# A change to a kernel

A Trainium2 kernel in raw Bass. Each change is traced through the code before it is run; then its result is given, and at the end why.

## The inputs

The reference program's inputs, by name, type and shape:

~~~text
x: float32 [16, 256, 512]
ctx_2048: float32 [16, 256, 512]
L0_attn_Wq: float32 [512, 512]
L0_attn_bq: float32 [512]
L0_attn_Wk: float32 [512, 512]
L0_attn_bk: float32 [512]
L0_attn_Wv: float32 [512, 512]
L0_attn_bv: float32 [512]
L0_attn_Wo: float32 [512, 512]
L0_attn_bo: float32 [512]
L0_attn_slopes: float32 [16]
L0_xattn_ssm_kernel: float32 [32, 512]
L0_xattn_D: float32 [32]
L0_ffn_router_gate: float32 [8, 512]
L0_ffn_expert_gate_up: float32 [8, 512, 512]
L0_ffn_expert_down: float32 [8, 256, 512]
~~~

## The kernel

This version passes the check below. Parts that the changes do not touch are left out, as marked.

~~~python
from contextlib import ExitStack
import concourse.bass as bass
from concourse import mybir
F32 = mybir.dt.float32
F32R = mybir.dt.float32r
BF16 = mybir.dt.bfloat16
I32 = mybir.dt.int32
U32 = mybir.dt.uint32
ALU = mybir.AluOpType
ACT = mybir.ActivationFunctionType
AX_X = mybir.AxisListType.X
P = 128
# ... lines 13 to 17 left out
def wait_apart(engine, semaphore, value, passed):
    engine.wait_ge(semaphore, value)
    engine.sem_inc(passed, 1)
def reciprocal_sqrt(pool, out, variance, var_eps, scratch, step, count, done, passed):
    pool.tensor_scalar(var_eps, variance, EPS, None, ALU.add).then_inc(step, 1)
    wait_apart(pool, step, count + 1, passed)
    pool.tensor_scalar(out.bitcast(I32), var_eps.bitcast(I32), -0.5, RSQRT_MAGIC, ALU.mult, ALU.add).then_inc(step, 1)
    n = 2
    for i in range(NEWTON_STEPS):
        wait_apart(pool, step, count + n, passed)
        pool.tensor_tensor(scratch, var_eps, out, ALU.mult).then_inc(step, 1)
        wait_apart(pool, step, count + (n + 1), passed)
        pool.tensor_tensor(scratch, scratch, out, ALU.mult).then_inc(step, 1)
        wait_apart(pool, step, count + (n + 2), passed)
        pool.tensor_scalar(scratch, scratch, -0.5, 1.5, ALU.mult, ALU.add).then_inc(step, 1)
        wait_apart(pool, step, count + (n + 3), passed)
        last = pool.tensor_tensor(out, out, scratch, ALU.mult)
# ... lines 35 to 38 left out
def build_decoder(nc, x, ctx_t, wq_t, bq, wk_t, bk, wv_t, bv, wo_t, bo, slopes,
                  ssm_kernel, ssm_d, router_t, gate_up, down, out):
    B, T, E = x.shape
    H = slopes.shape[0]
    DH = E // H
    TT = T // P
    EC = E // P
    NT = B * TT
    HPC = P // DH
    Q_SCALE = DH ** -0.5
    SH = ssm_kernel.shape[0]
    SD = T // SH
    NE = router_t.shape[1]
    FI = down.shape[1]
# ... lines 53 to 55 left out
    with ExitStack() as whole:
        def sem(name):
            return whole.enter_context(nc.semaphore(name))
        def sbuf(name, shape, dt=F32, scope=whole):
            return scope.enter_context(nc.sbuf_tensor(name, shape, dt))
        def psum(name, shape, scope):
            return scope.enter_context(nc.psum_tensor(name, shape, F32))
        passed = sem("passed")
        ident = sbuf("ident", [P, P])
        all_stats = sbuf("all_stats", [P, NT, 6])
        all_moments = sbuf("all_moments", [P, NT, 2])
        all_rstd = sbuf("all_rstd", [P, NT])
        var_eps = sbuf("var_eps", [P, NT])
# ... lines 69 to 79 stand in the diff
        ctx_view = ctx_t.rearrange("(m p) n -> p m n", p=P)
        x1_rows = nc.dram_tensor("x1_rows", [B * T, E], F32)
        x1_tiles = x1_rows.rearrange("(n p) e -> p n e", p=P)
        kernel_pad = nc.dram_tensor("kernel_pad", [SH, P + E], F32)
        N_TOK = B * T
        TOP = 2
        N_TILES = TOP * N_TOK // P + NE
        TOKEN, BACK, SCORE, PAIR_ROW = 0, 1, 2, 4
        NO_ROW = 1.0e6
        TABLE_ROWS = NE * N_TOK + NE * P
        row_table = nc.dram_tensor("row_table", [TABLE_ROWS, PAIR_ROW], F32)
        xn_rows = nc.dram_tensor("xn_rows", [N_TOK, E], F32)
        with ExitStack() as scope:
            def sb(name, shape, dt=F32):
                return sbuf(name, shape, dt, scope)
            WEIGHT_BUFS = 2
# ... lines 96 to 106 stand in the diff
            moments = sb("moments", [P, TT, 2])
            rstd = sb("rstd", [P, TT])
            x_mid = [sb(f"x_mid{i}", [P, TT, E]) for i in range(2)]
            wo = [sb(f"wo_{part}", [P, EC, E], F32R) for part in ("hi", "lo")]
            bq_col = sb("bq_col", [P, EC])
            bk_col = sb("bk_col", [P, EC])
            bv_row = sb("bv_row", [P, E])
# ... lines 114 to 139 stand in the diff
            stack_load = [sem(f"stack_load{r}") for r in range(HPC)]
            w_load = [sem(f"w_in_load{i}") for i in range(WEIGHT_BUFS)]
            w_hi_ready = sem("w_hi_ready")
            w_ready = sem("w_ready")
            small_load = sem("small_load")
            kernel_store = sem("kernel_store")
            free_row_step = sem("free_row_step")
            free_rows_store = sem("free_rows_store")
            consts = sem("consts")
            alibi_step = sem("alibi_step")
            alibi_ready = sem("alibi_ready")
            kernel_ready = sem("kernel_ready")
# ... lines 152 to 159 left out
            q_done = sem("q_done")
            q_kept = sem("q_kept")
            k_done = sem("k_done")
# ... lines 163 to 170 stand in the diff
            x1_aggregated = sem("x1_aggregated")
            x1_moments = sem("x1_moments")
            x1_rstd_step = sem("x1_rstd_step")
            scores_ready = sem("scores_ready")
            max_ready = sem("max_ready")
            probs_ready = sem("probs_ready")
            probs_t_ready = sem("probs_t_ready")
            probs_t_kept = [sem(f"probs_t_kept{i}") for i in range(2)]
            pv_ready = sem("pv_ready")
            inv_ready = sem("inv_ready")
            o_kept = sem("o_kept")
            def after(k, par):
                return (k, 1) if par == 0 else (k + 1, 0)
            def before(k, par):
                return (k, 0) if par == 1 else (k - 1, 1)
            def batch(k, par):
                return k * 2 + par
# ... lines 188 to 196 stand in the diff
                emit(0, 0, False, True)
                with eng.Fori(0, B // 2 - 1) as k:
                    emit(k, 1, True, True)
                    emit(k + 1, 0, True, True)
                emit(B // 2 - 1, 1, True, False)
            block = scope.enter_context(nc.Block())
            @block.sync
            def _(sp):
# ... lines 205 to 210 left out
                def store_x1(k, par):
                    b = batch(k, par)
# ... lines 213 to 216 left out
                n = 0
                for src in (wq_t, wk_t, wv_t, wo_t):
# ... lines 219 to 226 stand in the diff
                sp.wait_ge(free_row_step, 2)
                sp.dma_start(row_table.rearrange("(p k) c -> p k c", p=P), free_rows[:]).then_inc(free_rows_store, 16)
                sp.wait_ge(kernel_ready, 3)
                sp.dma_start(kernel_pad[:, :], kernel_row[:]).then_inc(kernel_store, 16)
                with sp.Fori(2, B // 2) as k:
                    for par in range(2):
                        store_x1(k - 2, par)
                        load_x(k, par)
                for par in range(2):
                    store_x1(B // 2 - 2, par)
                sp.wait_ge(v_done, B * TT)
                sp.wait_ge(bias_added, B * TT)
                for r in range(HPC):
                    sp.wait_ge(stack_load[r], B * STACK_LOADS)
                for par in range(2):
                    sp.wait_ge(x1_stored[par], GB // 2 * 16)
                sp.wait_ge(free_rows_store, 16)
                sp.dma_start(ctx_g[:], ctx_view[:, :, 0:GB * T]).then_inc(ctx_load, 16)
# ... lines 245 to 247 left out
                for par in range(2):
                    sp.wait_ge(x1_stored[par], B // 2 * 16)
                sp.wait_ge(kernel_store, 16)
            @block.gpsimd
            def _(pool):
                pool.memset(ident[:], 0.0).then_inc(consts, 1)
# ... lines 254 to 256 left out
                pool.iota(dist_i[:], pattern=[[-1, T + P]], base=P, channel_multiplier=1).then_inc(consts, 1)
                pool.memset(kernel_row[:, 0:P], 0.0).then_inc(kernel_ready, 1)
                pool.memset(free_rows[:], 0.0).then_inc(free_row_step, 1)
                pool.wait_ge(free_row_step, 1)
                pool.memset(free_rows[:, :, BACK:BACK + 1], NO_ROW).then_inc(free_row_step, 1)
                def rstd_of(k, par):
                    wait_apart(pool, moments_ready, batch(k, par) * TT + TT, passed)
                    reciprocal_sqrt(pool, rstd[:], moments[:, :, 1], var_eps[:, 0:TT], newton[:, 0:TT], rstd_step,
                                    batch(k, par) * RSTD_OPS, rstd_ready, passed)
                def add_output_bias(k, par):
                    b = batch(k, par)
                    pool.wait_ge(small_load, 16 * 7)
                    wait_apart(pool, xn_ready, b * TT + TT, passed)
                    if not (isinstance(k, int) and k == 0):
                        wait_apart(pool, x1_stored[par], k * 16, passed)
                        wait_apart(pool, x1_stats, b * TT - TT, passed)
# ... lines 273 to 275 left out
                def stack(k, par, r, q_part):
                    b = batch(k, par)
                    wait_apart(pool, q_kept if q_part else k_kept, b * (2 * EC) + 2 * EC, passed)
                    if not is_first(k, par):
                        wait_apart(pool, scores_ready, head(k, par, r * EC) + EC - H, passed)
                    to, parts = (q_stack, (q_hi, q_lo, q_hi)) if q_part else (k_stack, (k_hi, k_hi, k_lo))
                    for n, part in enumerate(parts):
                        pool.dma_start(to[n * DH:n * DH + DH, r, :, :], part[r * DH:r * DH + DH, :, :])\
# ... lines 284 to 287 left out
                rstd_of(0, 1)
                add_output_bias(0, 0)
# ... lines 290 to 297 stand in the diff
                            add_output_bias(*after(k, par))
# ... lines 299 to 304 stand in the diff
            @block.tensor
            def _(pe):
                def x_transposes(k, par, bank_read, read):
                    b = batch(k, par)
                    pe.wait_ge(xn_ready, b * TT + TT)
                    for half in range(2):
                        if bank_read is not None:
# ... lines 312 to 333 left out
                def token_rows(rows, w, tt, piece):
                    for e in (2 * piece, 2 * piece + 1):
                        for x_part, w_part in PARTS:
                            last = pe.matmul(ps_proj[:, tt, :], rows[x_part][:, e, tt * P:tt * P + P], w[w_part][:, e, :],
# ... lines 338 to 340 left out
                def v_rows(k, par, tt, piece):
                    if piece == 0:
                        pe.wait_ge(k_kept, batch(k, par) * (2 * EC) + (4 * tt + 4))
# ... lines 344 to 363 stand in the diff
                def scores(k, par, h):
                    b = batch(k, par)
# ... lines 366 to 368 left out
                    if not is_first(k, par, h):
# ... lines 370 to 374 left out
                def probs_transposes(k, par, h):
                    pe.wait_ge(probs_ready, head(k, par, h) + 1)
                    if not is_first(k, par, h):
                        pe.wait_ge(probs_t_kept[h % 2], batch(k, par) * (H // 2) + h // 2)
                    for jt in range(TT):
                        for tt in range(TT):
# ... lines 381 to 398 stand in the diff
                    for h in range(H):
                        if h + 2 < H:
# ... lines 401 to 408 stand in the diff
                        if has_after and h == O_SLOTS[-1]:
                            if has_before:
# ... lines 411 to 413 left out
                        if has_after:
                            for n in range(4):
                                if h == Q_SLOTS[n]:
                                    q_or_k(*nxt, n // 2, n % 2, wq, q_done)
                                if h == K_SLOTS[n]:
                                    q_or_k(*nxt, n // 2, n % 2, wk, k_done)
# ... lines 420 to 429 stand in the diff
                    pe.wait_ge(w_ready, halves)
                    for n in range(4):
                        q_or_k(0, 0, n // 2, n % 2, w, done)
                pe.wait_ge(w_ready, 6)
                for n in range(4):
                    v_rows(0, 0, n // 2, n % 2)
                pe.wait_ge(w_ready, 8)
# ... lines 437 to 444 stand in the diff
            def _(dve):
                def token_stats(k, par):
# ... lines 447 to 449 left out
                def token_moments(k, par):
                    wait_apart(dve, stats_ready, batch(k, par) * TT + TT, passed)
                    for tt in range(TT):
                        dve.bn_aggr(moments[:, tt, :], stats[:, tt, :]).then_inc(moments_ready, 1)
                def normalise(k, par, tt):
                    dve.wait_ge(rstd_ready, batch(k, par) + 1)
                    dve.tensor_scalar(xn[:, tt, :], x_in[par][:, tt, :], moments[:, tt, 0:1], rstd[:, tt:tt + 1],
                                      ALU.subtract, ALU.mult).then_inc(xn_ready, 1)
                def keep_t_lo(k, par, to, kept):
                    for half in range(2):
                        dve.wait_ge(kept, batch(k, par) * 4 + (2 * half + 1))
                        dve.tensor_tensor(to[1][:, 2 * half:2 * half + 2, :],
                                          ps_proj[:, half, :].rearrange("p (c t) -> p c t", t=T),
                                          to[0][:, 2 * half:2 * half + 2, :], ALU.subtract).then_inc(kept, 1)
                def keep_q_lo(k, par, half):
                    n = batch(k, par) * (2 * EC) + half * 4
                    for c in range(2):
                        f = 2 * half + c
                        dve.wait_ge(q_kept, n + (2 + c))
                        dve.scalar_tensor_tensor(q_lo[:, f, :], ps_proj[:, half, c * T:c * T + T], bq_col[:, f:f + 1],
                                                 q_hi[:, f, :], ALU.add, ALU.subtract).then_inc(q_kept, 1)
                def keep_k_lo(k, par, half):
                    n = batch(k, par) * (2 * EC) + half * 4
                    for c in range(2):
                        f = 2 * half + c
                        dve.wait_ge(k_kept, n + (2 + c))
                        dve.scalar_tensor_tensor(k_lo[:, f, :], ps_proj[:, half, c * T:c * T + T], bk_col[:, f:f + 1],
                                                 k_hi[:, f, :], ALU.add, ALU.subtract).then_inc(k_kept, 1)
                def keep_v(k, par, tt):
                    dve.wait_ge(v_done, batch(k, par) * TT + (tt + 1))
                    dve.tensor_tensor(v[par][:, tt, :], ps_proj[:, tt, :], bv_row[:], ALU.add).then_inc(v_kept, 1)
                def head_alibi(k, par, h):
                    if not is_first(k, par, h):
                        dve.wait_ge(max_ready, head(k, par, h) - 1)
                    dve.tensor_scalar(alibi[h % 2][:], dist_neg[:], slope_scaled[:, HEADS[h]:HEADS[h] + 1], None,
                                      ALU.mult).then_inc(alibi_ready, 1)
                def score_max(k, par, h):
                    g = head(k, par, h)
                    if not is_first(k, par, h):
                        dve.wait_ge(probs_ready, g - 1)
                    dve.wait_ge(alibi_ready, g + 1)
                    wait_apart(dve, scores_ready, g + 1, passed)
                    for tt in range(TT):
                        last = dve.tensor_tensor_reduce(neg_scores[h % 2][:, tt, :], ps_scores[h % 2][:, tt, :],
                                                        alibi[h % 2][:, P - P * tt:P - P * tt + T], -Q_SCALE, 3e38,
                                                        ALU.add, ALU.min, neg_max[par][:, h, tt:tt + 1])
                    last.then_inc(max_ready, 1)
# ... lines 497 to 515 stand in the diff
                    dve.wait_ge(bias_added, b * TT + TT)
                    dve.tensor_tensor(x_mid[par][:, tt, :], ps_proj[:, tt, :], x_mid[par][:, tt, :],
                                      ALU.add).then_inc(x1_ready, 1)
                def x1_statistics(k, par):
                    b = batch(k, par)
# ... lines 521 to 523 left out
                    wait_apart(dve, x1_stats, b * TT + TT, passed)
# ... lines 525 to 528 left out
                def step(k, par, has_before, has_after):
                    prev, nxt = before(k, par), after(k, par)
                    for h in range(H):
# ... lines 532 to 535 left out
                        if h + 1 < H:
                            score_max(k, par, h + 1)
                        elif has_after:
                            score_max(*nxt, 0)
                        if h + 2 < H:
                            head_alibi(k, par, h + 2)
# ... lines 542 to 550 stand in the diff
                            x1_statistics(*prev)
                        if has_after:
                            if h == 0 and has_before:
# ... lines 554 to 557 left out
                            if h == O_SLOTS[-1]:
# ... lines 559 to 571 left out
                def split_lo(n):
                    w, half = halves[n]
                    dve.wait_ge(w_hi_ready, n + 1)
                    dve.tensor_tensor(w[1][:, 2 * half:2 * half + 2, :], w_in[n % WEIGHT_BUFS][:],
                                      w[0][:, 2 * half:2 * half + 2, :], ALU.subtract).then_inc(w_ready, 1)
# ... lines 577 to 585 left out
                dve.tensor_copy(dist[:], dist_i[:]).then_inc(alibi_step, 1)
                dve.wait_ge(alibi_step, 1)
                dve.tensor_scalar(dist_neg[:], dist[:], -1.0, None, ALU.mult).then_inc(alibi_step, 1)
                dve.wait_ge(alibi_step, 2)
                dve.tensor_tensor(dist_neg[:], dist_neg[:], dist[:], ALU.min).then_inc(alibi_step, 1)
                dve.tensor_scalar(slope_scaled[:], slope_row[:], 1 / Q_SCALE, None, ALU.mult).then_inc(alibi_step, 1)
# ... lines 592 to 601 left out
                split_lo(6)
                split_lo(7)
                dve.wait_ge(alibi_step, 4)
# ... lines 605 to 616 stand in the diff
            @block.scalar
            def _(act):
                def keep_t_hi(k, par, to, done, kept):
                    for half in range(2):
                        act.wait_ge(done, batch(k, par) * 2 + (half + 1))
                        if half:
                            act.wait_ge(kept, batch(k, par) * 4 + 2)
                        act.activation(to[0][:, 2 * half:2 * half + 2, :], ps_proj[:, half, :], ACT.Copy)\
                            .then_inc(kept, 1)
                def keep_q_hi(k, par, half):
                    act.wait_ge(q_done, batch(k, par) * 2 + (half + 1))
                    if half == 0 and not is_first(k, par):
                        for r in range(HPC):
                            act.wait_ge(stack_load[r], batch(k, par) * STACK_LOADS)
                    if half:
                        act.wait_ge(q_kept, batch(k, par) * (2 * EC) + 4)
# ... lines 633 to 636 left out
                def keep_k_hi(k, par, half):
                    act.wait_ge(k_done, batch(k, par) * 2 + (half + 1))
                    if half == 0 and not is_first(k, par):
                        for r in range(HPC):
                            act.wait_ge(stack_load[r], batch(k, par) * STACK_LOADS)
                    if half:
                        act.wait_ge(k_kept, batch(k, par) * (2 * EC) + 4)
                    for c in range(2):
                        f = 2 * half + c
                        act.activation(k_hi[:, f, :], ps_proj[:, half, c * T:c * T + T], ACT.Identity,
                                       bias=bk_col[:, f:f + 1]).then_inc(k_kept, 1)
                def exponentials(k, par, h):
                    g = head(k, par, h)
                    act.wait_ge(max_ready, g + 1)
                    if not is_first(k, par, h):
                        act.wait_ge(probs_t_ready, g - 1)
# ... lines 653 to 666 stand in the diff
                        if h == 0 and has_before and H - 1 not in VECTOR_HEADS:
# ... lines 668 to 679 stand in the diff
                            if has_after and h == Q_SLOTS[2 * half + 1]:
                                keep_q_hi(*nxt, half)
                            if has_after and h == K_SLOTS[2 * half + 1]:
                                keep_k_hi(*nxt, half)
                for dst, src in ((bq_col, bq), (bk_col, bk)):
                    act.dma_start(dst[:], src).then_inc(small_load, 16)
                for dst, src in ((bv_row, bv), (bo_row, bo), (slope_row, slopes)):
                    act.dma_start(dst[:], src.partition_broadcast(P)).then_inc(small_load, 16)
                act.dma_start(d_col[:], ssm_d.rearrange("(h o) -> h o", o=1)).then_inc(small_load, 16)
                act.dma_start(kernel_row[:, P:], ssm_kernel).then_inc(small_load, 16)
# ... lines 690 to 696 stand in the diff
                split_hi(1)
                keep_t_hi(0, 0, xn_t, xt_done, xt_kept)
                split_hi(2)
# ... lines 700 to 704 left out
                split_hi(5)
                for half in range(2):
                    keep_k_hi(0, 0, half)
# ... lines 708 to 717 stand in the diff
        def pair_segments():
            segments = [(0, 0, 0, SD)]
            for d in range(1, SD // 2):
                segments += [(d * SD, 0, d, SD - d), (d * SD + SD - d, SD - d, 0, d)]
            return segments + [(SD // 2 * SD, 0, SD // 2, SD // 2)]
# ... lines 723 to 730 stand in the diff
            prods = [sb(f"prods{i}", [P, EC, GB, SD, SD]) for i in range(2)]
            xn_g = [sb(f"xn_g{i}", [P, TT, E]) for i in range(2)]
            ps_y = [psum(f"ps_y{i}", [P, EC, E], scope) for i in range(2)]
# ... lines 734 to 760 left out
            def _(sp):
                for g in range(2):
                    if g:
                        sp.wait_ge(pairs_ready, SH)
                        sp.dma_start(ctx_g[:], ctx_view[:, :, GB * T:]).then_inc(ctx_load, 16)
                    with sp.Fori(0, SH // TAP_BUFS) as k:
                        for r in range(TAP_BUFS):
                            sp.wait_ge(y_ready, k * TAP_BUFS + (g * SH + r + 1 - TAP_BUFS + Y_START))
# ... lines 769 to 771 left out
            def _(pool):
                def form_pairs(g, k, par):
                    pool.wait_ge(y_ready, k * 2 + (g * SH + par + 1 - 2 + Y_START))
# ... lines 775 to 779 left out
                def fold(g, k, par):
                    wait_apart(pool, prods_ready, k * 2 + (g * SH + par + 1 + PRODS_START), passed)
# ... lines 782 to 800 left out
            def _(pe):
# ... lines 802 to 812 left out
                def convolve(g, k, r):
# ... lines 814 to 816 left out
                    pe.wait_ge(tap_load[r], k * 16 + (g * (SH // TAP_BUFS) * 16 + 16))
# ... lines 818 to 824 left out
                for g in range(2):
# ... lines 826 to 830 left out
                    pe.wait_ge(c_xt_kept, (g + 1) * GB + XT_START)
# ... lines 832 to 834 left out
                    pe.wait_ge(z_ready, (g + 1) * SH + Z_START)
# ... lines 836 to 856 left out
            def _(dve):
# ... lines 858 to 862 left out
                def normalise(g, k, par):
                    n = k * 2 + (par + g * GB)
                    dve.wait_ge(c_xt_done, n + (1 - 2 + XT_DONE_START))
                    for tt in range(TT):
                        t = n * TT + tt
                        dve.tensor_scalar(xn_g[par][:, tt, :], row(x_res, t), all_moments[:, ds(t, 1), 0], all_rstd[:, ds(t, 1)],
                                          ALU.subtract, ALU.mult).then_inc(c_xn, 1)
# ... lines 870 to 885 left out
                def add_up(g, k, par):
                    wait_apart(dve, folded, k * 2 + (par + g * SH + 1), passed)
# ... lines 888 to 890 left out
                for g in range(2):
# ... lines 892 to 905 left out
                    dve.wait_ge(c_xt_kept, (g + 1) * GB + XT_START)
# ... lines 907 to 921 left out
        N_BATCHES = NT // BATCH
        ROUNDS = N_BATCHES // 2
# ... lines 924 to 930 stand in the diff
            def sb(name, shape, dt=F32):
# ... lines 932 to 938 stand in the diff
            def sb_in(part, name, shape, dt=F32):
                return sbuf(name, shape, dt, part)
            with ExitStack() as routing:
                xn_c = [sb_in(routing, f"xn_c{i}", [P, E]) for i in range(2 * BATCH)]
                w_half = [sb_in(routing, f"w_half{i}", [P, 2, 2 * FI]) for i in range(2)]
                xt_c = [sb_in(routing, f"xt_c{i}", [P, EC, P]) for i in range(2)]
                backward_i = sb_in(routing, "backward_i", [P, NE], I32)
# ... lines 946 to 995 left out
            w_load = sem("w_load")
# ... lines 997 to 1073 left out
            def split_lo(eng, half, e):
                lo, hi = [w[:, ds(e, 1), 2 * half:2 * half + 2, :].rearrange("p o c f -> p (o c) f")
                          for w in (w_gu_lo, w_gu_hi)]
                eng.tensor_tensor(lo, w_half[half][:], hi, ALU.subtract).then_inc(w_gu_ready[half], 1)
# ... lines 1078 to 1081 left out
            def _(sp):
                sp.dma_start(w_router[:], router_t.rearrange("(c p) n -> p c n", p=P)).then_inc(router_load, 16)
                for e in range(NE):
# ... lines 1085 to 1089 left out
                    sp.dma_start(w_down[:, e, :, :], down[e].rearrange("(c p) n -> p c n", p=P)).then_inc(w_load, 16)
# ... lines 1091 to 1100 left out
                def load_pairs(kk, r, last):
                    n = tile_no(kk, r)
                    if not first_round(kk):
                        wait_apart(sp, y_ready, n + 1 - RING + Y_START, passed)
                        wait_apart(sp, pair_load[r], kk * 16, passed)
                    first = sp.value_load(tile_row_i[0:1, ds(n, 1)], min_val=0, max_val=TABLE_ROWS - P)
                    sp.dma_start(pair_row[r][:], row_table[ds(first, P), :]).then_inc(pair_load[r], 16)
# ... lines 1108 to 1111 left out
            def _(pool):
# ... lines 1113 to 1131 left out
                def scatter_pairs(k, par, last):
                    wait_apart(pool, pair_rows_ready, batch_no(k, par) + 1, passed)
# ... lines 1134 to 1139 left out
                def route_step(k, par, last):
                    if not (first_round(k) and par == 0):
                        e = batch_no(*batch_before(k, par))
                        wait_apart(pool, w_gu_hi_ready, e * 2 + 2, passed)
# ... lines 1144 to 1148 left out
                def gather(kk, r):
                    n = tile_no(kk, r)
                    wait_apart(pool, take_ready, n + 1, passed)
                    if not (first_round(kk) and r < BUFS):
                        wait_apart(pool, st_done, n + 1 - BUFS, passed)
# ... lines 1154 to 1157 left out
                def tile_step(kk, r, last):
                    if exists(last, r, AHEAD):
                        gather(*at(kk, r, AHEAD))
                    wait_apart(pool, y_ready, tile_no(kk, r) + 1 + Y_START, passed)
                    if not (first_round(kk) and r == 0):
                        wait_apart(pool, y_scattered[(r - 1) % BUFS], turn(kk, r - 1) * 16 + 16, passed)
# ... lines 1164 to 1174 left out
            def _(pe):
# ... lines 1176 to 1264 left out
                pe.wait_ge(w_load, 16 * NE)
# ... lines 1266 to 1273 left out
            def _(act):
                act.sem_inc(nt_kept, NT_START)
                act.sem_inc(y_ready, Y_START)
                def split_hi(e):
                    act.wait_ge(x2_stored, e * 16 + 16)
                    for half in range(2):
                        act.wait_ge(w_half_load[half], e * 16 + 16)
                        act.activation(w_gu_hi[:, ds(e, 1), 2 * half:2 * half + 2, :].rearrange("p o c f -> p (o c) f"),
                                       w_half[half][:], ACT.Copy).then_inc(w_gu_hi_ready, 1)
# ... lines 1283 to 1285 left out
                def route_step(k, par, last):
                    for i in range(BATCH):
# ... lines 1288 to 1292 left out
                        act.dma_start(xn_view[:, ds(t, 1), :], xn_c[buf][:].unsqueeze(1)).then_inc(n_stored[buf], 16)
                        act.wait_ge(nt_done, t + 1)
                        act.activation(xt_c[i % 2][:], ps_x[:, i % 2, :], ACT.Copy).then_inc(nt_kept, 1)
# ... lines 1296 to 1304 left out
                def keep_st(kk, r):
                    act.wait_ge(st_done, tile_no(kk, r) + 1)
                    act.activation(st[r % 2][0][:], ps_x[:, r % 2, :], ACT.Copy).then_inc(st_hi_kept, 1)
                def silu_of(kk, r):
# ... lines 1309 to 1311 left out
                    act.activation(silu_g[r % 2][:], ps_gu[:, r % 2, 0:FI], ACT.Silu).then_inc(silu_ready, 1)
# ... lines 1313 to 1483 left out
def kernel(x, ctx_2048, L0_attn_Wq, L0_attn_bq, L0_attn_Wk, L0_attn_bk, L0_attn_Wv, L0_attn_bv,
# ... lines 1485 to 1489 left out
    B, T, E = x.shape
# ... lines 1491 to 1514 left out
~~~

## The check

Each version is built for the chip and then run in the instruction-level simulator with its race detector on. The run must end, and the outputs must be finite and agree with the reference within bounds. A version can fail by a data race, a semaphore race, a deadlock, NaN or inf, wrong values, a read of memory that it has not written, or a refusal by the build. The simulator fills memory that was never written with NaN and refuses most reads of bytes that still belong to an earlier tile. The race detector takes semaphore waits and drains, with what follows from them, as order. Queue order serves between TensorE's matmuls and transposes, except in the row-tile case below; on another engine it does not order a compute instruction's write after an earlier compute instruction's read, whatever the distance. It also counts as data races, when nothing orders them, two engines on one PSUM bank and 32-partition quadrant, reads included; two matmuls from different row tiles of one tiling mode into one bank and quadrant; and two Pool instructions in which different Q7 cores both read or both write the same 16 partitions, the cores being counted from each operand's start partition. A wait on an engine's compute instruction covers its earlier compute instructions. Most reads of SBUF or PSUM bytes last written under another tensor's name are refused, padding included.

## Change 1, to the kernel above

~~~diff
--- before.py
+++ after.py
@@ -69,11 +69,13 @@
         newton = sbuf("newton", [P, NT])
         GB = B // 2
         GT = GB * TT
+        FC = FI // P
         with ExitStack() as last_of_all:
+            w_down = sbuf("w_down", [P, NE, FC, E], scope=last_of_all)
             w_gu_hi = sbuf("w_gu_hi", [P, NE, EC, 2 * FI], F32R, scope=last_of_all)
         with ExitStack() as later:
+            ctx_g = sbuf("ctx_g", [P, EC, GB * T], scope=later)
             x_res = sbuf("x_res", [P, NT, E], scope=later)
-            ctx_g = sbuf("ctx_g", [P, EC, GB * T], scope=later)
         x1_load = [sem(f"x1_load{g}") for g in range(2)]
         ctx_load = sem("ctx_load")
         x1_rstd = sem("x1_rstd")
@@ -96,11 +98,9 @@
             wq, wk, wv = [[sb(f"{name}_{part}", [P, EC, E], F32R) for part in ("hi", "lo")]
                           for name in ("wq", "wk", "wv")]
             xn_t = [sb(f"xn_t_{part}", [P, EC, T], F32R) for part in ("hi", "lo")]
-            w_in = [sb(f"w_in{i}", [P, 2, E]) for i in range(WEIGHT_BUFS)]
             q_hi, q_lo, k_hi, k_lo = [sb(name, [P, EC, T], F32R) for name in ("q_hi", "q_lo", "k_hi", "k_lo")]
             x_in = [sb(f"x_in{i}", [P, TT, E]) for i in range(2)]
             xn = sb("xn", [P, TT, E])
-            free_rows = sb("free_rows", [P, TABLE_ROWS // P, PAIR_ROW])
             x1_stats_of = sb("x1_stats_of", [P, TT, 6])
             x1_moments_of = sb("x1_moments_of", [P, TT, 2])
             stats = sb("stats", [P, TT, 6])
@@ -114,26 +114,31 @@
             bo_row = sb("bo_row", [P, E])
             slope_row = sb("slope_row", [P, H])
             slope_scaled = sb("slope_scaled", [P, H])
-            dist_i = sb("dist_i", [P, T + P], I32)
-            dist = sb("dist", [P, T + P])
             dist_neg = sb("dist_neg", [P, T + P])
             alibi = [sb(f"alibi{i}", [P, T + P]) for i in range(2)]
-            kernel_row = sb("kernel_row", [SH, P + E])
             d_col = sb("d_col", [SH, 1])
             q_stack = sb("q_stack", [3 * DH, HPC, EC, T], F32R)
             k_stack = sb("k_stack", [3 * DH, HPC, EC, T], F32R)
             v = [sb(f"v{i}", [P, TT, E]) for i in range(2)]
             neg_scores = [sb(f"neg_scores{i}", [P, TT, T]) for i in range(2)]
             probs = [sb(f"probs{i}", [P, TT, T]) for i in range(2)]
-            probs_t = [sb(f"probs_t{i}", [P, TT, T]) for i in range(2)]
+            with ExitStack() as at_start:
+                w_in = [sbuf(f"w_in{i}", [P, 2, E], scope=at_start) for i in range(WEIGHT_BUFS)]
+                free_rows = sbuf("free_rows", [P, TABLE_ROWS // P, PAIR_ROW], scope=at_start)
+                dist_i = sbuf("dist_i", [P, T + P], I32, scope=at_start)
+                dist = sbuf("dist", [P, T + P], scope=at_start)
+            kernel_row = sb("kernel_row", [SH, P + E])
+            probs_t = [sb(f"probs_t{i}", [P, TT, T]) for i in range(2 * HPC)]
+            inv_b = sb("inv_b", [P, HPC, T])
+            inv_wide = sb("inv_wide", [P, TT, E])
             neg_max = [sb(f"neg_max{i}", [P, H, TT]) for i in range(2)]
             row_sum = [sb(f"row_sum{i}", [P, TT, H]) for i in range(2)]
             inv_sum = sb("inv_sum", [P, TT, H])
-            o_norm = sb("o_norm", [P, TT, E])
+            o_norm = sb("o_norm", [P, HPC, T])
             o_t = [sb(f"o_t_{part}", [P, EC, T], F32R) for part in ("hi", "lo")]
             ps_scores = [psum(f"ps_scores{i}", [P, TT, T], scope) for i in range(2)]
             ps_probs_t = [psum(f"ps_probs_t{i}", [P, TT, T], scope) for i in range(2)]
-            ps_o = psum("ps_o", [P, TT, E], scope)
+            ps_o = psum("ps_o", [P, HPC, T], scope)
             ps_proj = psum("ps_proj", [P, 2, E], scope)
             x_load = [sem(f"x_load{i}") for i in range(2)]
             x1_stored = [sem(f"x1_stored{i}") for i in range(2)]
@@ -163,8 +168,11 @@
             k_kept = sem("k_kept")
             v_done = sem("v_done")
             v_kept = sem("v_kept")
-            ot_done = sem("ot_done")
-            ot_kept = sem("ot_kept")
+            inv_spread = sem("inv_spread")
+            inv_kept = sem("inv_kept")
+            inv_wide_ready = sem("inv_wide_ready")
+            o_hi_kept = sem("o_hi_kept")
+            o_lo_kept = sem("o_lo_kept")
             wo_done = sem("wo_done")
             x1_ready = sem("x1_ready")
             x1_stats = sem("x1_stats")
@@ -188,9 +196,12 @@
             def head(k, par, h):
                 return k * (2 * H) + (par * H + h)
             HEADS = [c * HPC + r for r in range(HPC) for c in range(EC)]
-            O_SLOTS, Q_SLOTS, K_SLOTS, V_SLOTS = (2, 2, 3, 4), (5, 6, 6, 7), (8, 8, 9, 10), (11, 12, 13, 14)
+            INV_SLOT, NORM_SLOT = 1, 2
+            O_SLOTS, Q_SLOTS, K_SLOTS, V_SLOTS = (4, 5, 5, 6), (7, 8, 8, 9), (9, 10, 10, 11), (12, 13, 14, 15)
             VECTOR_HEADS = (1, 5, 9, 13)
             STACK_LOADS = 6 * 16
+            def quad(k, par, r):
+                return batch(k, par) * HPC + r
             def is_first(k, par, h=0):
                 return isinstance(k, int) and k == 0 and par == 0 and h < 2
             def steps(eng, emit):
@@ -219,8 +230,15 @@
                     for half in range(2):
                         if n >= WEIGHT_BUFS:
                             sp.wait_ge(w_ready, n + 1 - WEIGHT_BUFS)
-                        sp.dma_start(w_in[n % WEIGHT_BUFS][:],
-                                     src.rearrange("(h c p) f -> h p c f", h=2, p=P)[half]).then_inc(w_load[n % WEIGHT_BUFS], 16)
+                        if src is wo_t:
+                            by_quad = src.rearrange("(c r d) f -> c d r f", c=EC, r=HPC)
+                            for c in range(EC):
+                                sp.dma_start(w_in[n % WEIGHT_BUFS][c * DH:c * DH + DH, :, :],
+                                             by_quad[c][:, 2 * half:2 * half + 2, :]).then_inc(w_load[n % WEIGHT_BUFS], 16)
+                        else:
+                            sp.dma_start(w_in[n % WEIGHT_BUFS][:],
+                                         src.rearrange("(h c p) f -> h p c f", h=2, p=P)[half])\
+                                .then_inc(w_load[n % WEIGHT_BUFS], 16)
                         n += 1
                 load_x(1, 0)
                 load_x(1, 1)
@@ -290,8 +308,19 @@
                 for r in range(HPC):
                     for q_part in (True, False):
                         stack(0, 0, r, q_part)
+                def widen_inverses(k, par):
+                    b = batch(k, par)
+                    wait_apart(pool, inv_ready, b + 1, passed)
+                    if not is_first(k, par):
+                        wait_apart(pool, inv_spread, b * 2, passed)
+                    for tt in range(TT):
+                        last = pool.tensor_copy(inv_wide[:, tt, :].rearrange("p (h d) -> p h d", d=DH),
+                                                inv_sum[:, tt, :].unsqueeze(2).to_broadcast([P, H, DH]))
+                    last.then_inc(inv_wide_ready, 1)
                 def step(k, par, has_before, has_after):
                     for i in range(H):
+                        if has_before and i == 0:
+                            widen_inverses(*before(k, par))
                         if has_before and has_after and i == 1:
                             rstd_of(*after(k, par))
                         if has_after and i == 7:
@@ -299,6 +328,7 @@
                         if has_after and i in STACK_SLOTS:
                             stack(*after(k, par), *STACK_ORDER[STACK_SLOTS.index(i)])
                 steps(pool, step)
+                widen_inverses(B // 2 - 1, 1)
                 pool.wait_ge(x1_moments, GB)
                 reciprocal_sqrt(pool, all_rstd[:, 0:GT], all_moments[:, 0:GT, 1], var_eps[:, 0:GT], newton[:, 0:GT],
                                 x1_rstd_step, 0, x1_rstd, passed)
@@ -344,20 +374,20 @@
                     last = token_rows(xn_t, wv, tt, piece)
                     if piece == 1:
                         last.then_inc(v_done, 1)
-                def o_transposes(k, par, v_read):
-                    pe.wait_ge(o_kept, batch(k, par) * TT + TT)
+                def spread_inverses(k, par, v_read):
+                    pe.wait_ge(inv_wide_ready, batch(k, par) + 1)
                     for half in range(2):
                         if v_read is not None:
                             pe.wait_ge(v_kept, v_read + half)
                         for c in range(2):
+                            r = 2 * half + c
                             for tt in range(TT):
-                                e = 2 * half + c
                                 last = pe.transpose(ps_proj[:, half, c * T + tt * P:c * T + tt * P + P],
-                                                    o_norm[:, tt, e * P:e * P + P], ident[:])
-                        last.then_inc(ot_done, 1)
+                                                    inv_wide[:, tt, r * P:r * P + P], ident[:])
+                        last.then_inc(inv_spread, 1)
                 def output_rows(k, par, tt, piece):
                     if piece == 0:
-                        pe.wait_ge(ot_kept, batch(k, par) * 4 + 4)
+                        pe.wait_ge(o_lo_kept, batch(k, par) * 2 + 2)
                     last = token_rows(o_t, wo, tt, piece)
                     if piece == 1:
                         last.then_inc(wo_done, 1)
@@ -381,18 +411,20 @@
                             last = pe.transpose(ps_probs_t[h % 2][:, jt, tt * P:tt * P + P],
                                                 probs[h % 2][:, tt, jt * P:jt * P + P], ident[:])
                     last.then_inc(probs_t_ready, 1)
-                def pv(k, par, h):
+                def pv(k, par, r):
                     b = batch(k, par)
-                    if h == 0:
+                    if r == 0:
                         pe.wait_ge(v_kept, b * TT + TT)
-                        if not is_first(k, par):
-                            pe.wait_ge(o_kept, b * TT)
-                    pe.wait_ge(probs_t_kept[h % 2], b * (H // 2) + (h // 2 + 1))
-                    features = slice(HEADS[h] * DH, HEADS[h] * DH + DH)
-                    for tt in range(TT):
-                        for jt in range(TT):
-                            last = pe.matmul(ps_o[:, tt, features], probs_t[h % 2][:, jt, tt * P:tt * P + P],
-                                             v[par][:, jt, features], start=(jt == 0), stop=(jt == TT - 1))
+                    if r % 2 == 0 and not is_first(k, par):
+                        pe.wait_ge(o_kept, b * 2 - 1 + r // 2)
+                    for parity in range(2):
+                        pe.wait_ge(probs_t_kept[parity], b * (H // 2) + (r + 1) * (HPC // 2))
+                    for jt in range(TT):
+                        for c in range(EC):
+                            h = r * EC + c
+                            features = slice(HEADS[h] * DH, HEADS[h] * DH + DH)
+                            last = pe.matmul(ps_o[c * DH:c * DH + DH, r, :], v[par][:, jt, features],
+                                             probs_t[h % (2 * HPC)][:, jt, :], start=(jt == 0), stop=(jt == TT - 1))
                     last.then_inc(pv_ready, 1)
                 def step(k, par, has_before, has_after):
                     b, prev, nxt = batch(k, par), before(k, par), after(k, par)
@@ -401,8 +433,8 @@
                             scores(k, par, h + 2)
                         elif has_after:
                             scores(*nxt, h + 2 - H)
-                        if has_before and h == 1:
-                            o_transposes(*prev, b * TT + 1)
+                        if has_before and h == INV_SLOT:
+                            spread_inverses(*prev, b * TT + 1)
                         for n, slot in enumerate(O_SLOTS):
                             if has_before and h == slot:
                                 output_rows(*prev, n // 2, n % 2)
@@ -420,10 +452,10 @@
                                 if h == V_SLOTS[n]:
                                     v_rows(*nxt, n // 2, n % 2)
                         probs_transposes(k, par, h)
-                        if h:
-                            pv(k, par, h - 1)
-                        elif has_before:
-                            pv(*prev, H - 1)
+                        if h and h % EC == 0:
+                            pv(k, par, h // EC - 1)
+                        elif h == 0 and has_before:
+                            pv(*prev, HPC - 1)
                 pe.wait_ge(consts, 2)
                 x_transposes(0, 0, None, 0)
                 for w, done, halves in ((wq, q_done, 2), (wk, k_done, 4)):
@@ -437,8 +469,8 @@
                 scores(0, 0, 0)
                 scores(0, 0, 1)
                 steps(pe, step)
-                pv(B // 2 - 1, 1, H - 1)
-                o_transposes(B // 2 - 1, 1, None)
+                pv(B // 2 - 1, 1, HPC - 1)
+                spread_inverses(B // 2 - 1, 1, None)
                 for n in range(4):
                     output_rows(B // 2 - 1, 1, n // 2, n % 2)
             @block.vector
@@ -497,19 +529,25 @@
                 def keep_probs_t(k, par, h):
                     g = head(k, par, h)
                     dve.wait_ge(probs_t_ready, g + 1)
-                    if not is_first(k, par, h):
-                        dve.wait_ge(pv_ready, g - 1)
-                    dve.tensor_copy(probs_t[h % 2][:], ps_probs_t[h % 2][:]).then_inc(probs_t_kept[h % 2], 1)
-                def keep_o(k, par):
+                    if not (is_first(k, par) and h < 2 * EC):
+                        dve.wait_ge(pv_ready, quad(k, par, h // EC) - 1)
+                    dve.tensor_copy(probs_t[h % (2 * HPC)][:], ps_probs_t[h % 2][:]).then_inc(probs_t_kept[h % 2], 1)
+                def invert_sums(k, par):
                     b = batch(k, par)
-                    dve.wait_ge(pv_ready, b * H + H)
+                    dve.wait_ge(probs_ready, b * H + H)
                     dve.reciprocal(inv_sum[:], row_sum[par][:]).then_inc(inv_ready, 1)
-                    dve.wait_ge(inv_ready, b + 1)
-                    for tt in range(TT):
-                        dve.tensor_tensor(o_norm[:, tt, :].rearrange("p (h d) -> p h d", d=DH),
-                                          ps_o[:, tt, :].rearrange("p (h d) -> p h d", d=DH),
-                                          inv_sum[:, tt, :].unsqueeze(2).to_broadcast([P, H, DH]),
-                                          ALU.mult).then_inc(o_kept, 1)
+                def normalise_o(k, par):
+                    b = batch(k, par)
+                    for half in range(2):
+                        dve.wait_ge(pv_ready, b * HPC + 2 * half + 2)
+                        dve.wait_ge(inv_kept, b * 2 + (half + 1))
+                        dve.tensor_tensor(o_norm[:, 2 * half:2 * half + 2, :], ps_o[:, 2 * half:2 * half + 2, :],
+                                          inv_b[:, 2 * half:2 * half + 2, :], ALU.mult).then_inc(o_kept, 1)
+                def keep_o_lo(k, par):
+                    for half in range(2):
+                        dve.wait_ge(o_hi_kept, batch(k, par) * 2 + (half + 1))
+                        dve.tensor_tensor(o_t[1][:, 2 * half:2 * half + 2, :], o_norm[:, 2 * half:2 * half + 2, :],
+                                          o_t[0][:, 2 * half:2 * half + 2, :], ALU.subtract).then_inc(o_lo_kept, 1)
                 def add_attention(k, par, tt):
                     b = batch(k, par)
                     dve.wait_ge(wo_done, b * TT + (tt + 1))
@@ -542,9 +580,11 @@
                         elif has_after:
                             head_alibi(*nxt, h + 2 - H)
                         if has_before and h == 0:
-                            keep_o(*prev)
-                        if has_before and h == 1:
-                            keep_t_lo(*prev, o_t, ot_kept)
+                            invert_sums(*prev)
+                        if has_before and h == NORM_SLOT:
+                            normalise_o(*prev)
+                        if has_before and h == NORM_SLOT + 1:
+                            keep_o_lo(*prev)
                         if has_before and h in (O_SLOTS[1], O_SLOTS[3]):
                             add_attention(*prev, O_SLOTS.index(h) // 2)
                         if has_before and h == O_SLOTS[3] + 1:
@@ -605,12 +645,14 @@
                 head_alibi(0, 0, 0)
                 head_alibi(0, 0, 1)
                 score_max(0, 0, 0)
+                dve.wait_ge(free_rows_store, 16)
                 steps(dve, step)
                 last = (B // 2 - 1, 1)
                 if H - 1 in VECTOR_HEADS:
                     keep_probs_t(*last, H - 1)
-                keep_o(*last)
-                keep_t_lo(*last, o_t, ot_kept)
+                invert_sums(*last)
+                normalise_o(*last)
+                keep_o_lo(*last)
                 for tt in range(TT):
                     add_attention(*last, tt)
                 x1_statistics(*last)
@@ -653,14 +695,24 @@
                     for tt in range(TT):
                         last = act.activation(probs[h % 2][:, tt, :], neg_scores[h % 2][:, tt, :], ACT.Exp,
                                               bias=neg_max[par][:, h, tt:tt + 1], scale=-1.0,
-                                              accum_out=row_sum[par][:, tt, HEADS[h]:HEADS[h] + 1])
+                                              accum_out=row_sum[par][:, tt, h:h + 1])
                     last.then_inc(probs_ready, 1)
                 def keep_probs_t(k, par, h):
                     g = head(k, par, h)
                     act.wait_ge(probs_t_ready, g + 1)
-                    if not is_first(k, par, h):
-                        act.wait_ge(pv_ready, g - 1)
-                    act.activation(probs_t[h % 2][:], ps_probs_t[h % 2][:], ACT.Copy).then_inc(probs_t_kept[h % 2], 1)
+                    if not (is_first(k, par) and h < 2 * EC):
+                        act.wait_ge(pv_ready, quad(k, par, h // EC) - 1)
+                    act.activation(probs_t[h % (2 * HPC)][:], ps_probs_t[h % 2][:], ACT.Copy).then_inc(probs_t_kept[h % 2], 1)
+                def keep_inverses(k, par):
+                    for half in range(2):
+                        act.wait_ge(inv_spread, batch(k, par) * 2 + (half + 1))
+                        act.activation(inv_b[:, 2 * half:2 * half + 2, :], ps_proj[:, half, :], ACT.Copy)\
+                            .then_inc(inv_kept, 1)
+                def keep_o_hi(k, par):
+                    for half in range(2):
+                        act.wait_ge(o_kept, batch(k, par) * 2 + (half + 1))
+                        act.activation(o_t[0][:, 2 * half:2 * half + 2, :], o_norm[:, 2 * half:2 * half + 2, :], ACT.Copy)\
+                            .then_inc(o_hi_kept, 1)
                 def step(k, par, has_before, has_after):
                     prev, nxt = before(k, par), after(k, par)
                     for h in range(H):
@@ -668,12 +720,14 @@
                             keep_probs_t(*prev, H - 1)
                         if h and h - 1 not in VECTOR_HEADS:
                             keep_probs_t(k, par, h - 1)
-                        if has_before and h == 1:
-                            keep_t_hi(*prev, o_t, ot_done, ot_kept)
                         if h + 1 < H:
                             exponentials(k, par, h + 1)
                         elif has_after:
                             exponentials(*nxt, 0)
+                        if has_before and h == INV_SLOT:
+                            keep_inverses(*prev)
+                        if has_before and h == NORM_SLOT:
+                            keep_o_hi(*prev)
                         if has_after and h == O_SLOTS[-1]:
                             keep_t_hi(*nxt, xn_t, xt_done, xt_kept)
                         for half in range(2):
@@ -690,7 +744,7 @@
                 halves = [(w, half) for w in (wq, wk, wv, wo) for half in range(2)]
                 def split_hi(n):
                     w, half = halves[n]
-                    act.wait_ge(w_load[n % WEIGHT_BUFS], n // WEIGHT_BUFS * 16 + 16)
+                    act.wait_ge(w_load[n % WEIGHT_BUFS], n // WEIGHT_BUFS * 16 + (EC * 16 if w is wo else 16))
                     act.activation(w[0][:, 2 * half:2 * half + 2, :], w_in[n % WEIGHT_BUFS][:], ACT.Copy)\
                         .then_inc(w_hi_ready, 1)
                 split_hi(0)
@@ -708,10 +762,14 @@
                 split_hi(6)
                 split_hi(7)
                 exponentials(0, 0, 0)
+                act.wait_ge(w_ready, 8)
+                act.wait_ge(free_rows_store, 16)
+                act.wait_ge(alibi_step, 4)
                 steps(act, step)
                 if H - 1 not in VECTOR_HEADS:
                     keep_probs_t(B // 2 - 1, 1, H - 1)
-                keep_t_hi(B // 2 - 1, 1, o_t, ot_done, ot_kept)
+                keep_inverses(B // 2 - 1, 1)
+                keep_o_hi(B // 2 - 1, 1)
         PAIRS = SD * (SD + 1) // 2
         TAP_BUFS = 4
         FOLD = 2
@@ -723,8 +781,8 @@
         with ExitStack() as scope:
             def sb(name, shape, dt=F32):
                 return sbuf(name, shape, dt, scope)
+            sbuf("ctx_g_place", [P, EC, GB * T])
             sbuf("x_res_place", [P, NT, E])
-            sb("ctx_g_place", [P, EC, GB * T])
             q_g = sb("q_g", [P, EC, GB * T])
             taps = [sb(f"taps{i}", [P, E]) for i in range(TAP_BUFS)]
             pairs = [sb(f"pairs{i}", [P, EC, GB, PAIRS]) for i in range(2)]
@@ -924,7 +982,6 @@
         RING = 8
         BUFS = 4
         AHEAD = 3
-        FC = FI // P
         ROUTE_OPS = 24
         assert NE == 8 and N_TILES % RING == 0 and N_BATCHES % 2 == 0 and ROUNDS >= 2 and RING == 2 * BUFS
         with ExitStack() as scope:
@@ -932,7 +989,6 @@
                 return sbuf(name, shape, dt, scope)
             w_gu_lo = sb("w_gu_lo", [P, NE, EC, 2 * FI], F32R)
             w_gu = (w_gu_hi, w_gu_lo)
-            w_down = sb("w_down", [P, NE, FC, E])
             w_router = sb("w_router", [P, EC, NE])
             tile_expert_i = sb("tile_expert_i", [P, N_TILES], I32)
             tile_row_i = sb("tile_row_i", [P, N_TILES], I32)
~~~

### Trace

1. The diff, in order.
- `FC` moves up; `w_down` joins `last_of_all` ahead of `w_gu_hi`; `ctx_g` goes ahead of `x_res` in `later`.
- `w_in` and `free_rows` leave the front of the attention scope.
- `dist_i` and `dist` leave their place. A nested `at_start` stack now holds `w_in` x2, `free_rows`, `dist_i`, `dist`. After it closes come `kernel_row`, `probs_t` x8, `inv_b`, `inv_wide`.
- `o_norm` and `ps_o` become `[P, HPC, T]`.
- Semaphores: `ot_done`, `ot_kept` out; `inv_spread`, `inv_kept`, `inv_wide_ready`, `o_hi_kept`, `o_lo_kept` in.
- New slots and `quad`; `wo_t` loaded by four DMAs per half.
- Pool: `widen_inverses`. PE: `spread_inverses`, `pv` per quad.
- DVE: `invert_sums`, `normalise_o`, `keep_o_lo`, and a wait on `free_rows_store`.
- ACT: `keep_inverses`, `keep_o_hi`, `row_sum` indexed by `h`, and waits before `steps`.
- Later phases: `ctx_g_place` becomes whole-kernel; `w_down` and `FC` are removed from the last scope.

2. Shapes. `VECTOR_HEADS` goes to 13, `RSTD`-side code uses `TT` tiles, and `halves` of `[P, 2, E]` cover `[P, EC, E]`, so EC = 4. Then E = 512, and `STACK_LOADS = 6 * 16` with three parts each for q and k. Q/K PSUM use `ps_proj[:, half, c * T:c * T + T]` with two c in E columns, so T = 256 and TT = 2. Four features chunks by HPC = 4 give H = 16 and DH = 32.

3. `ps_o` and PSUM. `ps_scores` 2 x 2 KiB, `ps_probs_t` 2 x 2 KiB, `ps_o` 4 x 256 x 4 = 4 KiB, `ps_proj` 4 KiB: 16 KiB, eight banks, full and no more. In `pv`, is an open accumulation cleared by another `start`? For one r the four c write partitions 0, 32, 64, 96, four separate quadrants, and each quadrant gets jt = 0 then jt = 1. The Trainium skill's PSUM page gives the cleared region as bank by quadrant. The r sharing a bank ran to its end before, and its data are kept. That closes.

4. Reuse of `ps_o`. For batch b = 1, r = 0 waits `o_kept >= 1` and r = 2 waits `o_kept >= 2`; `normalise_o` of batch 0 increments once per half. Half 0 covers r 0 and 1, bank 0. The counts match.

5. `wo` loading. Half n = 6 uses `w_in[0]`. Earlier uses n = 0, 2, 4 give 48; four DMAs add 64, total 112. `split_hi(6)` waits `6 // 2 * 16 + EC * 16` = 48 + 64 = 112. n = 7 is the same on the other semaphore. Correct.

6. The inverse chain. DVE `invert_sums` -> `inv_ready` -> Pool `widen_inverses` -> `inv_wide_ready` -> PE `spread_inverses` -> ACT `keep_inverses` -> `inv_kept` -> DVE `normalise_o` -> `o_kept` -> ACT `keep_o_hi` -> `o_hi_kept` -> DVE `keep_o_lo`. Can `inv_sum` be overwritten while Pool reads it? DVE already waited `inv_kept` of the previous batch, which follows Pool's last copy. `inv_b` is rewritten by ACT after `keep_o_hi` waited on DVE's read. No cycle shows in the slots 0, 1, 2, 3.

7. `at_start` in bytes per partition. `w_in0` takes 2 x 512 x 4 = 4096, `w_in1` the same; then `free_rows`, `dist_i` (384 x 4 = 1536) and `dist` (1536). The `with` ends, so these addresses are given back, the scheme on which `later` and the `_place` tensors rest. The next allocation is `kernel_row = sb("kernel_row", [SH, P + E])`: 640 x 4 = 2560 bytes. It therefore starts where `w_in0` starts, and covers its bytes 0..2559 on SH partitions. `probs_t` begins at 2560 and covers the rest.

8. Are the late owners kept apart from the early ones? `probs_t` is first written in `steps`. ACT has `act.wait_ge(w_ready, 8)`, `act.wait_ge(free_rows_store, 16)`, `act.wait_ge(alibi_step, 4)`; DVE has `dve.wait_ge(free_rows_store, 16)` and did the `split_lo` reads itself, with `probs_t_ready` behind ACT's work. For `probs_t` the lines close it.

9. Is `kernel_row` a late owner too? No. Pool writes it at the very start: `pool.memset(kernel_row[:, 0:P], 0.0).then_inc(kernel_ready, 1)`, right after the iota, with no printed wait on `w_load`, `w_hi_ready` or `w_ready`. ACT writes it at its start as well: `act.dma_start(kernel_row[:, P:], ssm_kernel).then_inc(small_load, 16)`, after a run of DMA starts and no wait. SP reads it later after `sp.wait_ge(kernel_ready, 3)`.

10. The other side: SP's loop, n = 0, does `sp.dma_start(w_in[n % WEIGHT_BUFS][:], ...)`; the guard `if n >= WEIGHT_BUFS` is false, so nothing is waited for. It writes `w_in0` bytes 0..4095 on all 128 partitions. Pool's memset writes bytes 0..511 and ACT's DMA writes bytes 512..2559 on partitions 0..SH-1. Three queues, the same bytes, no semaphore joining them. The Trainium skill's DMA page says that nothing orders transfers across engines except a completion semaphore. In the version before the change, `kernel_row` had its own bytes.

11. What follows by value: whichever write lands last wins. Either `split_hi(0)` reads `wq` rows holding `ssm_kernel` bytes, or `kernel_pad` receives weights; later loads n = 2, 4, 6 go over `kernel_row` again. A refused read under another name is thus possible too, but it comes after the colliding writes.

12. Remaining places. `ctx_g` now lies on `wq` and `wk`, and SP waits `v_done` for all batches before its load; the matching `x_res` load is among the left-out lines. `w_down` lies at the old place of `ctx_g` and is loaded in a later block. Neither ranks above step 10.

13. Weighing: the unordered writes of `kernel_row` and `w_in0` exist on every schedule, at the start of the first block, before any read of either. The forecast is a data race in SBUF; a refused read or wrong values would be its later signs.

Verdict before the run: it fails with a data race (chance of passing: 4 in 100).

### Result

The version failed with a data race.

~~~text
RaceCondition: Single-core race (core 0)
WRITE(w_in0) without proper synchronization with prior op WRITE(kernel_row) which is Pool instruction #9, but this WRITE is only synchronized with Pool instructions through #4. The current op is SDMA packets on HWDGE queue of SP (qSPDynamicHW) engines 0,1,2,3,4,5,6,7,8,9,10,11,12,13,14,15 (#2 on engine 0).
Prior Instruction I-173 :  PL Memset out=[dt.float32@kernel_row_set:[[640, 32], [1, 128]]] mode=Const constant=0  update:S[kernel_ready]++1
Current Instruction I-54 :  SP DMACopy out=[dt.float32@w_in0_set:[[1024, 128], [512, 2], [1, 512]]] in=[dt.float32@in_wq_t_set:[[512, 128], [65536, 2], [1, 512]]] queue=qSPDynamicHW mode=Copy oob_is_err=True cce_op=AluOpType.bypass single_packet=False ant_dge_precooked=True  update:S[w_in_load0]+=16
~~~

## Trying a fix

Step 10 found it: Pool's memset of `kernel_row` columns 0..127 (32 rows of pitch 640) and SP's first weight load, `w_in0` from `wq_t`, share bytes with no wait between them. The moved `kernel_row` line set it off; its old place before `d_col` gives it its own bytes.

~~~diff
--- before.py
+++ after.py
@@ -117,4 +117,5 @@
             dist_neg = sb("dist_neg", [P, T + P])
             alibi = [sb(f"alibi{i}", [P, T + P]) for i in range(2)]
+            kernel_row = sb("kernel_row", [SH, P + E])
             d_col = sb("d_col", [SH, 1])
             q_stack = sb("q_stack", [3 * DH, HPC, EC, T], F32R)
@@ -128,5 +129,4 @@
                 dist_i = sbuf("dist_i", [P, T + P], I32, scope=at_start)
                 dist = sbuf("dist", [P, T + P], scope=at_start)
-            kernel_row = sb("kernel_row", [SH, P + E])
             probs_t = [sb(f"probs_t{i}", [P, TT, T]) for i in range(2 * HPC)]
             inv_b = sb("inv_b", [P, HPC, T])
~~~

`kernel_row` is allocated before `at_start`, so `w_in0` cannot cover it. The late list keeps its total, and `probs_t`, 16384 bytes per partition, becomes the first tensor over the released range. Its writers have the waits on `w_ready`, `free_rows_store` and `alibi_step`, or follow them through `probs_t_ready`. The counts of the quads and of the inverse chain agree. What remains is a second fault in left-out lines, such as the slots or the `x_res` load. Chance of passing: 80 in 100.

The patched version deadlocked.

~~~text
DeadlockException: Deadlock detected!
simulate(): machine quiescent with 17 timeline(s) still parked — deadlock:
  Core 0: SP waits for DVE, DVE waits for SP.
  The program has branches, so an instruction said to be still to come may never run.
  Core 0: SP is stuck at I-78 (EventSemaphore, just before kernel.py:221): xn_ready (Sem129) is 2 and must be >= 4. DVE I-2503 (TensorScalarPtr, kernel.py:488) would add 1, but comes 22 instructions after I-2478, where DVE is stuck; 5 more instructions would add to it.
  Core 0: DVE is stuck at I-2478 (EventSemaphore, just before kernel.py:525): free_rows_store (Sem120) is 0 and must be >= 16. SP I-81 (DMACopy, kernel.py:246) would add 16, but comes 2 instructions after I-78, where SP is stuck.
  Core 0: ACT is stuck at I-3474 (EventSemaphore, just before kernel.py:696): free_rows_store (Sem120) is 0 and must be >= 16. SP I-81 (DMACopy, kernel.py:
~~~

### A second try, on top of the first

The `kernel_row` race is gone; this is a second fault that it hid. SP is stuck at `xn_ready` 2 of 4, likely the wait in `load_x(1, 1)`, whose `x_in[1]` batch 1 must first leave. DVE adds the missing counts in `normalise` within `steps`, but is stuck just before at the change's `dve.wait_ge(free_rows_store, 16)`, value 0. ACT is stuck on the same count; its message is cut. SP issues the `row_table` store that adds 16 two instructions after I-78, so the two wait on each other. The waits are needed, since `probs_t` takes over the bytes of `free_rows`. The store must therefore be issued before SP waits for work inside `steps`. It needs only `free_row_step` 2, which Pool supplies at its start. It goes ahead of both `load_x` calls.

~~~diff
--- before.py
+++ after.py
@@ -241,8 +241,8 @@
                                 .then_inc(w_load[n % WEIGHT_BUFS], 16)
                         n += 1
+                sp.wait_ge(free_row_step, 2)
+                sp.dma_start(row_table.rearrange("(p k) c -> p k c", p=P), free_rows[:]).then_inc(free_rows_store, 16)
                 load_x(1, 0)
                 load_x(1, 1)
-                sp.wait_ge(free_row_step, 2)
-                sp.dma_start(row_table.rearrange("(p k) c -> p k c", p=P), free_rows[:]).then_inc(free_rows_store, 16)
                 sp.wait_ge(kernel_ready, 3)
                 sp.dma_start(kernel_pad[:, :], kernel_row[:]).then_inc(kernel_store, 16)
~~~

Pool reaches `free_row_step` 2 without waiting for SP, so the store is issued and completes; DVE and ACT can then enter `steps`, and `xn_ready` reaches 4 for SP. All eight weight halves are loaded by then, so ACT's `w_ready` 8 holds no second cycle. No count changes. The loop itself has not run yet, so a fault of its slots or of the later `ctx_g` and `x_res` places could still show. Chance of passing: 77 in 100.

The patched version passed the check.

The run confirms both moves together; the hunk that moves the store was not tried alone, and the patched version was not run on a chip. The patch cures both faults, adds no wait and keeps the reuse for `w_in`, `free_rows`, `dist_i` and `dist`; only `kernel_row` leaves the reused space. The first forecast put the remaining risk in left-out lines, but the hang ran through the printed `dve.wait_ge(free_rows_store, 16)`. That the stuck wait is in `load_x(1, 1)` stays a guess. The first try's "The late list keeps its total" is false: the list loses the 2560 bytes of `kernel_row`, and its end stays where it was. The second try's "The waits are needed" is too strong for DVE: its first `probs_t` write, head 1, already follows ACT's waits through `probs_ready` and `probs_t_ready`.

## Why change 1 failed

Two rules decide the case. The first comes from the code and the first message: off TensorE, a compute instruction may access reused space only where waits or drains, or what follows from them, keep it apart from the other owner's accesses, as a rule by putting the new owner's first write after the old owner's last access. The new ACT and DVE waits before `steps` do that for `probs_t`, not for a buffer written at the start. Before the change `kernel_row` was a separate allocation, live together with `w_in`.

The second comes from the deadlock: a new wait must not stand ahead of work that the signalling queue needs before it reaches the signal. Before the change neither DVE nor ACT waited for `free_rows_store` before `steps`, so the store could stand behind both `load_x` calls.

A chip would be harmed by the first fault: the Trainium skill's DMA page leaves completion semaphores as the order, and in the failing version `w_in0` is loaded three more times before SP issues the `kernel_pad` store. The circular wait would hang there as well.

The trace in hindsight. Steps 7, 9 and 10 decided it, with the exact pair.

Step 12 is false in "`w_down` lies at the old place of `ctx_g`": `w_down` is first in `last_of_all`, so it starts at the shared base, where `x_res` stood first in the old `later`; `ctx_g` starts there only now. Its "lies on `wq` and `wk`" and step 7's "covers the rest" rest on B, which is 16 by the shape of `x`.

Steps 9 and 10 rested partly on left-out Pool and SP lines; the first result settles that no wait there orders the pair.

Step 8 took the new `free_rows_store` waits as order and did not ask whether SP could reach the store. The second run showed that it could not. The search for a cycle in step 6 covered only the inverse chain. The patched version, with the store ahead of both loads, passed; the body of `load_x` is left out.

To carry over. When allocations move behind a closed scope so as to reuse its space, list the first write of every later tensor on each queue that writes it, memsets and DMAs at kernel start included, and find the order, direct or through other waits, that keeps it apart from the old owner's accesses. For each wait added for this, check that the signalling queue reaches its signal without needing work that stands behind the wait.
